# A change to a kernel

A Trainium2 kernel in raw Bass for eight cores. Each change is traced through the code before it is run; then its result is given, and at the end why.

## The inputs

From the reference program:

~~~python
kernel_name = 'mk_seq_preln_d1_jaxref_2048_b43df5'
~~~

The reference program's inputs, by name, type and shape, before any split over the cores:

~~~text
L0_attn_x: float32 [4, 4096, 2048]
L0_attn_Wq: float32 [2048, 2048]
L0_attn_bq: float32 [2048]
L0_attn_Wk: float32 [2048, 2048]
L0_attn_bk: float32 [2048]
L0_attn_Wv: float32 [2048, 2048]
L0_attn_bv: float32 [2048]
L0_attn_Wo: float32 [2048, 2048]
L0_attn_bo: float32 [2048]
L0_ffn_w_gate: float32 [8192, 2048]
L0_ffn_w_up: float32 [8192, 2048]
L0_ffn_w_down: float32 [2048, 8192]
~~~

## The kernel

This version passes the check below. Parts that the changes do not touch are left out, as marked.

~~~python
import numpy as np
from contextlib import ExitStack
import concourse.bass as bass
import concourse.mybir as mybir
from concourse.bass_utils import run_bass_kernel_spmd
F32 = mybir.dt.float32
BF16 = mybir.dt.bfloat16
FP8 = mybir.dt.float8e4
I32 = mybir.dt.int32
AF = mybir.ActivationFunctionType
ALU = mybir.AluOpType
AX = mybir.AxisListType
D = 2048
S = 4096
NH = 16
DH = 128
DF = 8192
OWN = 2048
NIC = D // 128
NW_OWN = OWN // 512
NW_KV = S // 512
NKB = S // 128
TWO_PI = 2.0 * np.pi
CH = float(np.round(TWO_PI * 2 ** 11) * 2.0 ** -11)
CM = float(np.round((TWO_PI - CH) * 2 ** 25) * 2.0 ** -25)
CL = float(np.round((TWO_PI - CH - CM) * 2 ** 39) * 2.0 ** -39)
CR = float(np.float32(TWO_PI - CH - CM - CL))
IH = float(np.float32(1.0 / TWO_PI))
IL = float(np.float32(1.0 / TWO_PI - IH))
PH = float(np.float32(np.pi / 2))
PM2 = float(np.float32(np.pi / 2 - PH))
PL2 = float(np.float32(np.pi / 2 - PH - PM2))
PIM = float(np.nextafter(np.float32(np.pi), np.float32(0.0)))
MAGIC = float(3 * 2 ** 51)
RND = float(3 * 2 ** 22)
SCALE = float(np.float32(1.0 / np.sqrt(128.0)))
class _RInst:
    __slots__ = ("incs",)
    def __init__(self):
        self.incs = []
    def then_inc(self, sem, val=1):
        self.incs.append((sem, val))
        return self
class Rec:
    FUSE = ("tensor_tensor", "tensor_scalar", "scalar_tensor_tensor", "tensor_copy",
            "tensor_reduce", "reciprocal", "memset", "activation")
    def __init__(self, name):
        self.name = name
        self.ops = []
        self.seen = {}
    def _op(self, meth, *a, **k):
        inst = _RInst()
        self.ops.append((meth, a, k, inst))
        return inst
    def __getattr__(self, meth):
        if meth.startswith("_") or meth in ("name", "ops", "seen", "replay"):
            raise AttributeError(meth)
        return lambda *a, **k: self._op(meth, *a, **k)
    def replay(self, eng):
        held = None
        for meth, a, k, inst in self.ops:
            if meth == "wait_ge":
                if held is not None:
                    eng.wait_ge(*held)
                held = a
                continue
            fuse = held is not None and meth in self.FUSE and "accum_out" not in k
            if held is not None and not fuse:
                eng.wait_ge(*held)
            real = getattr(eng, meth)(*a, **k)
            if fuse:
                real.wait_op(held[0], held[1], "sem-ge")
            held = None
            for sem, val in inst.incs:
                real.then_inc(sem, val)
        if held is not None:
            eng.wait_ge(*held)
class Sem:
    def __init__(self, h, name):
        self.h = h
        self.name = name
        self.v = 0
    def inc(self, inst, n=1):
        inst.then_inc(self.h, n)
        self.v += n
        return self.v
def build_program(upto=99):
    nc = bass.Bass("TRN2", target_bir_lowering=False)
    d_xkv = nc.dram_tensor("xkv", [S, D], F32, kind="ExternalInput")
    d_WqT = nc.dram_tensor("WqT", [D, D], F32, kind="ExternalInput")
    d_WkT = nc.dram_tensor("WkT", [D, D], F32, kind="ExternalInput")
    d_WvT = nc.dram_tensor("WvT", [D, D], F32, kind="ExternalInput")
    d_WoT = nc.dram_tensor("WoT", [D, D], F32, kind="ExternalInput")
    d_bqT = nc.dram_tensor("bqT", [128, NH], F32, kind="ExternalInput")
    d_bkT = nc.dram_tensor("bkT", [128, NH], F32, kind="ExternalInput")
    d_bqS = nc.dram_tensor("bqS", [128, NH], F32, kind="ExternalInput")
    d_bkS = nc.dram_tensor("bkS", [128, NH], F32, kind="ExternalInput")
    d_bvb = nc.dram_tensor("bvb", [128, D], F32, kind="ExternalInput")
    d_bob = nc.dram_tensor("bob", [128, D], F32, kind="ExternalInput")
    d_wgT = nc.dram_tensor("wgT", [D, DF], F32, kind="ExternalInput")
    d_wuT = nc.dram_tensor("wuT", [D, DF], F32, kind="ExternalInput")
    d_wdT = nc.dram_tensor("wdT", [DF, D], F32, kind="ExternalInput")
    d_qpos = nc.dram_tensor("qpos", [1, OWN], F32, kind="ExternalInput")
    d_pos = nc.dram_tensor("pos", [1, NKB + 128], F32, kind="ExternalInput")
    d_kpos = nc.dram_tensor("kpos", [128, NKB], F32, kind="ExternalInput")
    d_jcol = nc.dram_tensor("jcol", [128, 1], F32, kind="ExternalInput")
    d_sgn = nc.dram_tensor("sgn", [128, 1], F32, kind="ExternalInput")
    d_ident = nc.dram_tensor("ident", [128, 128], F32, kind="ExternalInput")
    d_out = nc.dram_tensor("out", [OWN, D], F32, kind="ExternalOutput")
    d_xlnkv = nc.dram_tensor("xlnkv", [S, D], BF16)
    d_qT = nc.dram_tensor("qTd", [D, OWN], BF16)
    d_kT = nc.dram_tensor("kTd", [D, S], BF16)
    d_v = nc.dram_tensor("vd", [NH, 128, NKB, 128], BF16)
    d_x1 = nc.dram_tensor("x1d", [OWN, D], F32)
    d_xint = nc.dram_tensor("xintd", [OWN, D], BF16)
    d_h = nc.dram_tensor("hd", [NW_OWN, DF // 512, 128, 2048], F32)
    d_w0 = nc.dram_tensor("w0d", [16, 128, 1024], FP8)
    d_wdt = nc.dram_tensor("wdtd", [4, 8, 128, 4096], FP8)
    Y = Rec("sync")
    T = Rec("tensor")
    V = Rec("vector")
    Sc = Rec("scalar")
    G = Rec("gpsimd")
    RECS = [Y, T, V, Sc, G]
    st = ExitStack()
    sems = []
    def mksem(name):
        s = Sem(st.enter_context(nc.semaphore(name)), name)
        sems.append(s)
        return s
    sT = mksem("sT")
    sV = mksem("sV")
    sS = mksem("sS")
    sG = mksem("sG")
    dm = {n: mksem("d_" + n) for n in
          ["misc", "x0", "x1", "xt0", "xt1", "w0", "st0", "st1", "q0", "q1",
           "kv0", "kv1", "c0", "c1", "h0", "h1", "o0", "o1", "p0", "p1",
           "g0", "g1", "u0", "u1", "dd0", "dd1", "wr0", "wr1", "wr2", "tn0",
           "tn1", "wa0", "wa1", "wb0", "wb1", "gx0", "gx1", "gs0", "gs1", "gi",
           "W0", "W1", "W2", "xl0", "xl1", "xl2", "ls0", "ls1", "bv", "bv1", "bv2", "kv2", "kv3", "tw", "ts", "vs0", "vs1", "vs2", "vs3",
           "r0", "r1", "r2"] + [f"t{w}" for w in range(8)]}
    def wait(rec, *toks):
        for sem, val in toks:
            if val > rec.seen.get(sem.name, 0):
                rec.seen[sem.name] = val
                rec.wait_ge(sem.h, val)
    def barrier_all():
        for r in RECS:
            wait(r, *[(s, s.v) for s in sems])
    sb = lambda name, shape, dt: st.enter_context(nc.sbuf_tensor(name, shape, dt))
    g_ones_row = sb("g_ones_row", [1, 128], F32)
    g_ones_col = sb("g_ones_col", [128, 1], F32)
    g_ident = sb("g_ident", [128, 128], BF16)
    g_sxinv = sb("g_sxinv", [128, NW_OWN * 4], F32)
    g_rec127 = sb("g_rec127", [128, 1], F32)
    g_hamax = sb("g_hamax", [128, NW_OWN * 4], F32)
    wstats = {}
    for mi in range(3):
        wstats[mi] = (sb(f"p4a_swn{mi}", [128, 1], F32),
                      sb(f"p4a_tau{mi}", [128, 1], F32),
                      sb(f"p4a_ntau{mi}", [128, 1], F32))
    pA = st.enter_context(ExitStack())
    sbA = lambda name, shape, dt: pA.enter_context(nc.sbuf_tensor(name, shape, dt))
    g_mask2 = sbA("g_mask2", [128, 256], BF16)
    g_onesb = sbA("g_onesb", [128, 128], BF16)
    g_negB = sbA("g_negB", [128, NH], F32)
    p01 = st.enter_context(ExitStack())
    sb01 = lambda name, shape, dt: p01.enter_context(nc.sbuf_tensor(name, shape, dt))
    g_sel = sb01("g_sel", [128, 31], BF16)
    g_nB = sb01("g_nB", [128, 4], F32)
# ... lines 171 to 180 left out
    big = [st.enter_context(nc.psum_tensor(f"big{i}", [128, 1024], F32)) for i in range(2)]
    pb = [big[i // 2][:, (i % 2) * 512:(i % 2 + 1) * 512] for i in range(4)]
    pb += [st.enter_context(nc.psum_tensor(f"pb{i}", [128, 512], F32))[:] for i in (4, 5)]
    prel = [(sT, 0)] * 8
    def vop(meth, *a, **k):
        wait(V, (sV, sV.v))
        return sV.inc(getattr(V, meth)(*a, **k))
    def sop(meth, *a, **k):
        wait(Sc, (sS, sS.v))
        return sS.inc(getattr(Sc, meth)(*a, **k))
    def gop(meth, *a, **k):
        wait(G, (sG, sG.v))
        return sG.inc(getattr(G, meth)(*a, **k))
    def top(meth, *a, **k):
        return sT.inc(getattr(T, meth)(*a, **k))
    gop("memset", g_ones_row[:], 1.0)
    gop("memset", g_ones_col[:], 1.0)
    gop("memset", g_onesb[:], 1.0)
    gop("memset", g_sel[:], 0.0)
    gop("memset", g_sel[:, 15:16], 1.0)
    gop("memset", g_Bd[:], 0.0)
    gop("memset", g_c10k[:], 10000.0)
    gop("memset", g_c127[:], 127.0)
    gop("memset", g_sxinv[:], 0.0)
    memtok = (sG, sG.v)
    def mean_of(mi, col, bank, free, tot):
        b_swn, b_tau, b_ntau = wstats[mi]
        wait(T, (sV, sV.v), free)
        top("matmul", bank[0:1, 0:1], col, g_ones_col[:], start=True, stop=True)
        wait(V, (sT, sT.v))
        vop("tensor_scalar", tot[:], bank[0:1, 0:1], 1.0 / (D * DF), 1e-5, ALU.mult, ALU.max)
        wait(T, (sV, sV.v))
        top("matmul", bank[:, 0:1], g_ones_row[:], tot[:], start=True, stop=True)
        wait(V, (sT, sT.v))
        vop("tensor_scalar", b_swn[:], bank[:, 0:1], -1.0, None, ALU.mult)
        vop("tensor_scalar", b_tau[:], bank[:, 0:1], 0.5, None, ALU.mult)
        vop("tensor_scalar", b_ntau[:], bank[:, 0:1], -0.5, None, ALU.mult)
    with ExitStack() as p1:
        sb1 = lambda name, shape, dt: p1.enter_context(nc.sbuf_tensor(name, shape, dt))
        banks = pb + [p1.enter_context(nc.psum_tensor(f"p1b{i}", [128, 512], F32))[:]
# ... lines 221 to 227 left out
        lnS = sb1("p1_lnS", [128, 3 * 32], F32)
        wcol = sb1("p1_wcol", [128, 64], F32)
        wtot = sb1("p1_wtot", [128, 6], F32)
        wa_tot = sb1("p1_watot", [1, 1], F32)
        wat = [R1[:, 4096 + i * 1024:5120 + i * 1024] for i in range(2)]
        posr = W0f[0:1, 1792:1952]
        qposr = vo[0][0:1, 0:256].bitcast(F32)
        xsem = [dm["xl0"], dm["xl1"], dm["xl2"]]
        x7 = xT[7][:].bitcast(F32)
        xb = [R1[:, 0:2048], R1[:, 2048:4096], x7[:, 0:2048]]
        lnb = [R1[:, 4096:5120].bitcast(BF16), x7[:, 2048:3072].bitcast(BF16)]
        NEARLY = 28
        xslot = [b % 3 if b < NEARLY else b % 2 for b in range(NKB)]
        lslot = [b % 2 if b < NEARLY else 0 for b in range(NKB)]
        def x_load(b):
            xsem[xslot[b]].inc(Sc.dma_start(xb[xslot[b]], d_xkv.ap()[b * 128:(b + 1) * 128, :]),
                               16)
        def x_load_after(b):
            later = [c for c in range(b + 1, NKB) if xslot[c] == xslot[b]]
            if later:
                x_load(later[0])
        for b in range(3):
            x_load(b)
        for ap_d, t_s in [(d_jcol, g_jcol), (d_sgn, g_sgn), (d_bqT, g_bqT), (d_bkT, g_bkT),
                          (d_bqS, g_bqS), (d_bkS, g_bkS), (d_kpos, g_kpos)]:
            dm["misc"].inc(Y.dma_start(t_s[:], ap_d.ap()), 16)
        dm["misc"].inc(Y.dma_start(qposr, d_qpos.ap()[0:1, 0:128]), 16)
        bvsem = [dm["bv"], dm["bv1"], dm["bv2"], dm["bv2"]]
        bvbuf = {0: R1[:, 5120:5632], 1: R1[:, 5632:6144], 2: bvt[:], 3: bvt[:]}
        def bv_load(g, *frees):
            wait(Y, *frees)
            bvsem[g].inc(Y.dma_start(bvbuf[g], d_bvb.ap()[:, g * 512:(g + 1) * 512]), 16)
            return (bvsem[g], bvsem[g].v)
        bvtok = {g: bv_load(g) for g in range(2)}
        misctok = (dm["misc"], dm["misc"].v)
        wld = [dm["W0"], dm["W1"], dm["W2"]]
        wtok = {}
        KQ = [(k, g) for k in ("k", "q") for g in range(8)]
        WV = [W0f, W1f, W2f, W1f]
        WSRC = {"v": d_WvT, "k": d_WkT, "q": d_WqT}
# ... lines 268 to 273 left out
        def W_load(u, *frees):
            wait(G, *frees)
            cw = 512 if u[0] == "v" else 256
            for part in range(4):
                src = WSRC[u[0]].ap()[part * 512:(part + 1) * 512,
                                      u[1] * cw:(u[1] + 1) * cw].rearrange(
                    "(c p) o -> p c o", p=128)
                dst = wbuf[u][:, part * 4 * cw:(part + 1) * 4 * cw].rearrange(
                    "p (c o) -> p c o", c=4)
                wsm[u].inc(G.dma_start(dst, src), 16)
            wtok[u] = (wsm[u], wsm[u].v)
# ... lines 285 to 290 left out
        wait(T, (sV, sV.v), memtok)
        top("matmul", banks[7][:, 0:1], g_ones_row[:], g_c127[:], start=True, stop=True)
        wait(T, misctok)
        top("matmul", banks[6][:, 0:128], g_ones_row[:], qposr, start=True, stop=True)
        wait(V, (sT, sT.v), misctok)
        vop("tensor_copy", g_rec127[:], banks[7][:, 0:1])
# ... lines 297 to 305 left out
        def ln_stats(b):
            sl = xslot[b]
            st3 = lnS[:, (b % 3) * 32:(b % 3 + 1) * 32]
            wait(V, (xsem[sl], xsem[sl].v))
            for i in range(4):
                sV.inc(V.bn_stats(st3[:, i * 6:(i + 1) * 6], xb[sl][:, i * 512:(i + 1) * 512]))
            vop("bn_aggr", st3[:, 24:26], st3[:, 0:24])
            vop("tensor_scalar", st3[:, 26:27], st3[:, 25:26], 1e-5, None, ALU.add)
            wait(Sc, (sV, sV.v))
            sop("activation", st3[:, 27:28], st3[:, 26:27], AF.Ln)
            sop("activation", st3[:, 28:29], st3[:, 27:28], AF.Exp, bias=0.0, scale=-0.5)
            return (sS, sS.v)
# ... lines 318 to 358 left out
        x7free = {w: [] for w in range(NW_KV)}
        vsem = [dm["vs0"], dm["vs1"], dm["vs2"], dm["vs3"]]
        vfree = [None] * 4
        nbank = [0]
# ... lines 363 to 408 left out
        items = []
        for mi, (wd, Rr, Cc) in enumerate([(d_wgT, D, DF), (d_wuT, D, DF)]):
            for ti in range(Rr // 128):
                for c in range(Cc // 1024):
                    items.append((mi, wd.ap()[ti * 128:(ti + 1) * 128, c * 1024:(c + 1) * 1024]))
        wsem = [dm["wb0"], dm["wb1"]]
        wfree = [(sV, sV.v)] * 2
        wi = [0]
        wpend = []
        def wa_load():
            k = wi[0]
            if k >= len(items):
                return
            wi[0] += 1
            sl = k % 2
            wait(Y, wfree[sl])
            wsem[sl].inc(Y.dma_start(wat[sl], items[k][1]), 16)
            wpend.append((k, (wsem[sl], wsem[sl].v)))
        def wa_reduce():
            if not wpend:
                return
            k, tok = wpend.pop(0)
            sl = k % 2
            j = k % 64
            if sl == 0:
                wait(V, tok, *([wcoltok[0]] if j == 0 and k else []))
                sV.inc(V.tensor_reduce(wcol[:, j // 2:j // 2 + 1], wat[sl], AX.X, ALU.add,
                                       apply_absolute_value=True))
                wfree[sl] = (sV, sV.v)
            else:
                wait(Sc, tok, *([wcoltok[0]] if j == 1 and k > 1 else []))
                sS.inc(Sc.activation(wat[sl], wat[sl], AF.Abs,
                                     accum_out=wcol[:, 32 + j // 2:33 + j // 2]))
                wfree[sl] = (sS, sS.v)
            if j == 63:
                wait(V, (sS, sS.v), (sV, sV.v))
                vop("tensor_reduce", wtot[:, k // 64:k // 64 + 1], wcol[:], AX.X, ALU.add)
                wcoltok[0] = (sV, sV.v)
            wa_load()
        wcoltok = [None]
        def wa_step():
            wa_reduce()
        wa_load()
        wa_load()
        tt = [W0f[:, i * 320:(i + 1) * 320] for i in range(4)]
        tsm = W0f[:, 1280:1344]
        ttab = W0f[:, 1344:1664]
        tbase = W0f[:, 1664:1792]
        wait(Y, vlast[0])
        dm["misc"].inc(Y.dma_start(posr, d_pos.ap()), 16)
        postok = (dm["misc"], dm["misc"].v)
        hi, lo, w1, w2 = tt
        NT = NKB + 128
        def tables():
# ... lines 463 to 469 left out
            wait(T, (sV, sV.v), bankfree[bk], postok)
            top("matmul", banks[bk][:, 0:1], g_ones_row[:], tsm[0:1, 1:2], start=True, stop=True)
            top("matmul", banks[bk][:, 128:128 + NT], g_ones_row[:], posr, start=True,
                stop=True)
            wait(Sc, (sT, sT.v))
            sop("activation", sm(2), banks[bk][:, 0:1], AF.Identity)
# ... lines 476 to 515 left out
        def table_block(b, which):
            sinP, cosP = ttab[:, NKB:NT], ttab[:, NT + NKB:2 * NT]
            tab, c0 = (Ctab, 0) if which == 0 else (Stab, 64)
            out = tab[:, b * 128:(b + 1) * 128]
            vop("tensor_scalar", out, cosP, tbase[:, c0 + b:c0 + b + 1], None, ALU.mult)
            vop("scalar_tensor_tensor", out, sinP, tbase[:, c0 + 32 + b:c0 + 33 + b], out,
                ALU.mult, ALU.add)
        bvtok[2] = bv_load(2, vfree[2], vfree[3])
        for g in (2, 3):
# ... lines 525 to 527 left out
            for b in range(NKB):
                v_unit(b, g)
                wa_step()
                if g == 2 and b == 0:
                    tables()
                if b > 0:
# ... lines 534 to 576 left out
        def square():
            i, kind, h, w, nw, rtok, dtok = sqq.pop(0)
            e3 = i % 3
            wait(Sc, rtok, sqfree[e3])
            sS.inc(Sc.activation(sq[e3], ro[e3], AF.Square))
            rofree[e3] = [dtok, (sS, sS.v)]
            normq.append((i, kind, h, w, nw, (sS, sS.v)))
        def norm():
# ... lines 585 to 592 left out
            if w == nw - 1:
                wait(V, (sT, sT.v))
                nm = nmk if kind == "k" else nmq
                vop("tensor_reduce", nm[0:16, h:h + 1], pN[0:16, :], AX.X, ALU.max)
                pNfree[0] = (sV, sV.v)
        i = 0
# ... lines 599 to 601 left out
        for gi, u in enumerate(KQ):
            kind, g = u
            wb = wbuf[u]
            nw = NW_KV if kind == "k" else NW_OWN
            if gi + 1 < len(KQ):
                W_load(KQ[gi + 1], vend if gi == 0 else wlast[gi - 1])
            for hh in range(2):
                h = g * 2 + hh
                for w in range(nw):
# ... lines 611 to 626 left out
                    ropeq.append((i, kind, h, w, nw, qtok, bk))
                    if len(ropeq) > 1:
                        rope_tail()
                    if len(sqq) > 1:
                        square()
                    if len(normq) > 1:
                        norm()
                    wa_step()
# ... lines 635 to 642 left out
        while wpend:
            wa_reduce()
        wait(V, (sS, sS.v))
        for mi in range(2):
            vop("tensor_tensor", wtot[:, 2 * mi:2 * mi + 1], wtot[:, 2 * mi:2 * mi + 1],
                wtot[:, 2 * mi + 1:2 * mi + 2], ALU.add)
            mean_of(mi, wtot[:, 2 * mi:2 * mi + 1], banks[mi], bankfree[mi], wa_tot)
        identf = R1[:, 4096:4224]
        wait(V, identtok, *wfree)
        vop("tensor_copy", identf, g_ident[:])
        wait(T, (sV, sV.v), *[bankfree[b] for b in (3, 4)])
        for j, nm in enumerate((nmk, nmq)):
            sT.inc(T.transpose(banks[3 + j][:, 0:128], nm, identf))
            wait(V, (sT, sT.v))
            vop("tensor_reduce", g_nB[0:16, j:j + 1], banks[3 + j][0:16, 0:16], AX.X, ALU.max)
        wait(Sc, (sV, sV.v))
        sop("activation", g_nB[0:16, 0:2], g_nB[0:16, 0:2], AF.Ln)
# ... lines 660 to 666 left out
        wait(T, (sV, sV.v), bankfree[5])
        top("matmul", banks[5][:, 0:NH], ones128, g_Bd[:], start=True, stop=True)
        wait(V, (sT, sT.v))
        vop("tensor_copy", g_negB[:], banks[5][:, 0:NH])
# ... lines 671 to 674 left out
    NTB = OWN // 128
    with ExitStack() as p2:
        p2l = ExitStack()
        p2r = ExitStack()
        sb2 = lambda name, shape, dt: p2l.enter_context(nc.sbuf_tensor(name, shape, dt))
        sb3 = lambda name, shape, dt: p2r.enter_context(
            nc.sbuf_tensor(name, shape, dt, side="right"))
        sbk = lambda name, shape, dt: p2.enter_context(
            nc.sbuf_tensor(name, shape, dt, side="right"))
        pb67 = [st.enter_context(nc.psum_tensor(f"p2b{i}", [128, 512], F32)) for i in (6, 7)]
        psum_s, psum_o = pb67
        ctxp = [pb[4], pb[5]]
        x1b = [sbk(f"p2_x1{i}", [128, D], F32) for i in range(2)]
        xib = sbk("p2_xi", [128, D], BF16)
        bst = sbk("p2_bst", [128, 24], F32)
        bag = [sbk(f"p2_bag{i}", [128, 2], F32) for i in range(2)]
        rs = [sbk(f"p2_rs{i}", [128, 1], F32) for i in range(2)]
        cw = [sbk(f"p2_cw{i}", [128, 1], F32) for i in range(6)]
        wsum = sbk("p2_wsum", [128, 1], F32)
        wmean = sbk("p2_wmean", [128, 1], F32)
        g_bob = sb3("p2_bob", [128, D], F32)
        xres = [sb3(f"p2_xr{i}", [128, D], F32) for i in range(2)]
        Wosb = sb3("p2_Wo", [128, NIC * D], BF16)
        ctxT1 = sb3("p2_ctxT1", [128, NH * 512], BF16)
        ctxT = [sb2("p2_ctxT0", [128, NH * 512], BF16), ctxT1]
        qTb = [sb2(f"p2_qT{i}", [128, 512], BF16) for i in range(3)]
        kvR = sb2("p2_kv", [128, 18432], BF16)
        NEB = 4
        LAG = 3
        Eb = [sb2(f"p2_E{i}", [128, 1024], BF16) for i in range(NEB)]
        rinv = sb2("p2_rinv", [128, 512], F32)
        twf = sb2("p2_twf", [128, 1024], F32)
        twp = sb2("p2_twp", [128, 1024], BF16)
        two = sb2("p2_two", [128, 1024], FP8)
        dm["misc"].inc(Y.dma_start(g_bob[:], d_bob.ap()), 16)
        bobtok = (dm["misc"], dm["misc"].v)
        WP = 512
        NWA = 2
        wat = [sb2(f"p2_wa{i}", [128, WP], F32) for i in range(NWA)]
        wcol = sb2("p2_wcol", [128, 32], F32)
        wtot = sb2("p2_wtot", [128, DF * D // (128 * WP * 32)], F32)
        wasem = [dm["wb0"], dm["wb1"]]
        wafree = [None, None]
        waq = [(ti, c) for ti in range(DF // 128) for c in range(D // WP)]
        wapend = []
        wan = [0]
        def wa_load():
            if waq:
                ti, c = waq.pop(0)
                sl = wan[0] % 2
                if wafree[sl]:
                    wait(Sc, wafree[sl])
                wasem[sl].inc(Sc.dma_start(wat[sl][:], d_wdT.ap()[ti * 128:(ti + 1) * 128,
                                                                 c * WP:(c + 1) * WP]), 16)
                wapend.append((wan[0], (wasem[sl], wasem[sl].v)))
                wan[0] += 1
        def wa_reduce():
            if wapend:
                k, tok = wapend.pop(0)
                wait(V, tok)
                j = k % 32
                if j == 0:
                    wait(V, (sV, sV.v))
                sV.inc(V.tensor_reduce(wcol[:, j:j + 1], wat[k % 2][:], AX.X, ALU.add,
                                       apply_absolute_value=True))
                wafree[k % 2] = (sV, sV.v)
                if j == 31:
                    vop("tensor_reduce", wtot[:, k // 32:k // 32 + 1], wcol[:], AX.X, ALU.add)
        wsem = dm["w0"]
        for part in range(4):
            rows = d_WoT.ap()[part * 512:(part + 1) * 512, :].rearrange(
                "(c p) o -> p c o", p=128)
            dst3 = Wosb[:, part * 4 * D:(part + 1) * 4 * D].rearrange(
                "p (c o) -> p c o", c=4)
            wsem.inc(G.dma_start(dst3, rows), 16)
        hsem = [dm["kv0"], dm["kv1"], dm["xt0"], dm["kv2"], dm["kv3"]]
        heads = [(t, h) for t in range(NW_OWN) for h in range(NH)]
        htok = {}
        hdone = {}
        LAST3 = 3 * NH - 1
        def kv_of(n):
            if n <= LAST3:
                b = (n % 3) * 6144
                return kvR[:, b:b + 3072], kvR[:, b + 3072:b + 6144], n % 3
            b = ((n - LAST3 - 1) % 2) * 8192
            return kvR[:, b:b + 4096], kvR[:, b + 4096:b + 8192], 3 + (n - LAST3 - 1) % 2
        def load_head(n):
            if n >= len(heads):
                return
            t, h = heads[n]
            kt, vt, sl = kv_of(n)
            if n > LAST3 + 2:
                wait(Y, hdone[n - 2])
            elif n > LAST3:
                wait(Y, hdone[n - 2], hdone[n - 3])
            elif n >= 3:
                wait(Y, hdone[n - 3])
            if n >= 3:
                wait(Y, hdone[n - 3])
            W = 1024 * (t + 1)
            hsem[sl].inc(Y.dma_start(qTb[n % 3][:], d_qT.ap()[h * 128:(h + 1) * 128,
                                                            t * 512:(t + 1) * 512]), 16)
            hsem[sl].inc(Y.dma_start(kt[:, :W], d_kT.ap()[h * 128:(h + 1) * 128, :W]), 16)
            hsem[sl].inc(Y.dma_start(
                vt[:, :W], d_v.ap()[h].rearrange("p k d -> p (k d)")[:, :W]), 16)
            htok[n] = (hsem[sl], hsem[sl].v)
        load_head(0)
        load_head(1)
        load_head(2)
        wa_load()
        wa_load()
        def pairs_of(t):
            diag = [(8 * t + j, 8 * t + 4 + j, j * 128) for j in range(4)]
            return diag + [(2 * i, 2 * i + 1, None) for i in range(4 * t)]
        scfree = [(sS, 0), (sS, 0)]
        Efree = [None] * NEB
        sumfree = [(sS, 0)]
        ctxfree = [(sV, 0), (sV, 0)]
        ctxTfree = [None, None]
        ctxdone = {}
        wofree = {}
        xsem = [dm["gx0"], dm["gx1"]]
        x1sem = [dm["gs0"], dm["gs1"]]
        xisem = dm["gi"]
        xrfree = [(sV, 0), (sV, 0)]
        x1free = [[], []]
        xifree = []
        xistored = {}
        xrtok = {}
        vq = []
        def xr_load(tb):
            if tb >= NTB:
                return
            sl = tb % 2
            r = ((tb // 4) * 8 + tb % 4) * 128
            wait(G, xrfree[sl])
            xsem[sl].inc(G.dma_start(xres[sl][:], d_xkv.ap()[r:r + 128, :]), 16)
            tok = (xsem[sl], xsem[sl].v)
            def add_bo():
                wait(V, tok, bobtok)
                xrtok[tb] = (sV, vop("tensor_tensor", xres[sl][:], xres[sl][:], g_bob[:],
                                     ALU.add))
            return add_bo
        def ln2(tb):
# ... lines 819 to 823 left out
            def store_x1():
                wait(G, (sV, sV.v))
                x1sem[sl].inc(G.dma_start(d_x1.ap()[tb * 128:(tb + 1) * 128, :], x1[:]), 16)
            def stats(i):
                def f():
                    if i == 0:
                        store_x1()
                    vop("bn_stats", bst[:, i * 6:(i + 1) * 6], x1[:, i * 512:(i + 1) * 512])
                return f
            def aggr():
                vop("bn_aggr", bag[sl][:], bst[:])
                vop("tensor_scalar", rs[sl][:], var, 1e-5, None, ALU.add)
                wait(Sc, (sV, sV.v))
                sop("activation", rs[sl][:], rs[sl][:], AF.Ln)
                sop("activation", rs[sl][:], rs[sl][:], AF.Exp, bias=0.0, scale=-0.5)
            def fmax():
                vop("tensor_reduce", mx, x1[:], AX.X, ALU.max)
            def fmin():
                vop("tensor_reduce", mn, x1[:], AX.X, ALU.min)
            def cols():
                vop("tensor_tensor", a, mx, mean, ALU.subtract)
                vop("tensor_tensor", b, mean, mn, ALU.subtract)
                vop("tensor_tensor", a, a, b, ALU.max)
                wait(V, (sS, sS.v))
                vop("tensor_tensor", a, a, rs[sl][:], ALU.mult)
                vop("tensor_scalar", a, a, 1e-5, None, ALU.max)
                vop("tensor_scalar", g_sxinv[:, tb:tb + 1], a, g_rec127[:], None, ALU.mult)
                vop("reciprocal", b, g_sxinv[:, tb:tb + 1])
                vop("tensor_tensor", s6, rs[sl][:], b, ALU.mult)
                vop("tensor_tensor", s7, mean, s6, ALU.mult)
                vop("tensor_scalar", s7, s7, -1.0, None, ALU.mult)
            def scale():
                wait(V, (x1sem[sl], x1sem[sl].v))
                vop("tensor_scalar", x1[:], x1[:], s6, s7, ALU.mult, ALU.add)
            def rnd():
                wait(V, *xifree)
                vop("tensor_scalar", xib[:], x1[:], RND, -RND, ALU.add, ALU.add)
                x1free[sl] = [(sV, sV.v)]
                wait(G, (sV, sV.v))
                xisem.inc(G.dma_start(d_xint.ap()[tb * 128:(tb + 1) * 128, :], xib[:]), 16)
                xifree[:] = [(xisem, xisem.v)]
                xistored[tb] = (xisem, xisem.v)
            return [stats(0), stats(1), stats(2), stats(3), aggr, fmax, fmin, cols, scale, rnd]
        def wo_group(w, g, bank):
            tbl, dmc = g // 4, g % 4
            tb = w * 4 + tbl
            def mm(c):
                def f():
                    if c == 0:
                        wait(T, (wsem, wsem.v), ctxdone[(w, NH - 1)])
                        if bank in wofree:
                            wait(T, wofree[bank])
                    m = T.matmul(WOB[bank],
                                 ctxT[w % 2][:, c * 512 + tbl * 128:c * 512 + (tbl + 1) * 128],
                                 Wosb[:, c * D + dmc * 512:c * D + (dmc + 1) * 512],
                                 start=(c == 0), stop=(c == NH - 1))
                    if c == NH - 1:
                        sT.inc(m)
                        if g == 15:
                            ctxTfree[w % 2] = (sT, sT.v)
                        evac()
                return f
            def evac():
                if tb not in xrtok:
                    pend.pop(tb)()
                wait(V, (sT, sT.v), xrtok[tb], *(x1free[tb % 2] if dmc == 0 else []))
                vop("tensor_tensor", x1b[tb % 2][:, dmc * 512:(dmc + 1) * 512], WOB[bank],
                    xres[tb % 2][:, dmc * 512:(dmc + 1) * 512], ALU.add)
                wofree[bank] = (sV, sV.v)
                if dmc == 3:
                    xrfree[tb % 2] = (sV, sV.v)
                    vq.extend(ln2(tb))
                    nxt = xr_load(tb + 2)
                    if nxt:
                        pend[tb + 2] = nxt
            return [mm(c) for c in range(NH)]
        WOB = {0: psum_o[:], 1: pb[0], 2: pb[1], 3: pb[2], 4: pb[3]}
        pend = {0: xr_load(0), 1: xr_load(1)}
        fillq = []
        steps = []
        for n, (t, h) in enumerate(heads):
            pl = pairs_of(t)
            for i, pr in enumerate(pl):
                steps.append((n, t, h, i, len(pl), pr))
        done = []
        epi = []
        def consume(g):
            n, t, h, i, np_, (ka, kb, c0) = steps[g]
            vt = kv_of(n)[1]
            e = g % NEB
            cx = ctxp[n % 2]
            wait(T, done[g])
            if i == 0:
                wait(T, ctxfree[n % 2])
            for half, kk in enumerate((ka, kb)):
                lo = c0 or 0
                T.matmul(cx[:, lo:512], vt[:, kk * 128:(kk + 1) * 128],
                         Eb[e][:, half * 512 + lo:(half + 1) * 512],
                         start=(i == 0 and half == 0), stop=(i == np_ - 1 and half == 1))
            if i == 0:
                wait(T, sumfree[0])
            for half in range(2):
                lo = c0 or 0
                m = T.matmul(psum_s[:, lo:512], g_onesb[:],
                             Eb[e][:, half * 512 + lo:(half + 1) * 512],
                             start=(i == 0 and half == 0), stop=(i == np_ - 1 and half == 1))
            sT.inc(m)
            Efree[e] = (sT, sT.v)
            if i == np_ - 1:
                hdone[n] = (sT, sT.v)
                epi.append((n, t, h, (sT, sT.v)))
        def epilogue():
            n, t, h, tok = epi.pop(0)
            r = rinv
            wait(Sc, tok)
            wait(Sc, ctxfree[(n + 1) % 2])
            sop("activation", r[:], psum_s[:], AF.Identity)
            sumfree[0] = (sS, sS.v)
            wait(V, (sS, sS.v))
            vop("reciprocal", r[:], r[:])
            if h == 0 and ctxTfree[t % 2]:
                wait(V, ctxTfree[t % 2])
            vop("tensor_tensor", ctxT[t % 2][:, h * 512:(h + 1) * 512], ctxp[n % 2], r[:],
                ALU.mult)
            ctxfree[n % 2] = ctxdone[(t, h)] = (sV, sV.v)
            if n + 3 <= LAST3:
                load_head(n + 3)
            elif n >= LAST3 - 1:
                load_head(n + 2)
# ... lines 953 to 957 left out
        def tern0(j, step):
            wT, tau, ntau = ((d_wgT, tau_g, ntau_g), (d_wuT, tau_u, ntau_u))[j % 2]
            grp = j // 2
            if step == 0:
                if twfree[0]:
                    wait(Sc, twfree[0])
                dm["tw"].inc(Sc.dma_start(
                    twf[:].rearrange("p (c o) -> p c o", c=2),
                    wT.ap()[grp * 256:(grp + 1) * 256, 0:512].rearrange(
                        "(c p) o -> p c o", p=128)), 16)
            elif step == 1:
                wait(V, (dm["tw"], dm["tw"].v))
                vop("tensor_scalar", twp[:], twf[:], tau[:], None, ALU.is_gt)
            else:
# ... lines 972 to 976 left out
                wait(G, (sV, sV.v))
                dm["ts"].inc(G.dma_start(d_w0.ap()[j], two[:]), 16)
                tstok[0] = (dm["ts"], dm["ts"].v)
        for g in range(len(steps) + LAG):
            if g < len(steps):
                n, t, h, i, np_, (ka, kb, c0) = steps[g]
                if t == NW_OWN - 1 and 1 <= h <= 8 and i % 8 in (0, 4, 6):
                    tern0(2 * (h - 1) + i // 8, (0, 4, 6).index(i % 8))
                kt = kv_of(n)[0]
                if t > 0 and h > 0 and i == 0:
                    fillq.extend(wo_group(t - 1, h - 1, 0))
                    if h == NH - 1:
                        fillq.extend(wo_group(t - 1, 15, 0))
                if i == 0:
                    fillrate = -(-len(fillq) // np_)
                bank = big[g % 2]
                wait(T, scfree[g % 2])
                if i == 0:
                    wait(T, htok[n])
                lo = c0 or 0
                for half, kk in enumerate((ka, kb)):
                    m = T.matmul(bank[:, half * 512 + lo:(half + 1) * 512],
                                 kt[:, kk * 128:(kk + 1) * 128],
                                 qTb[n % 3][:, lo:512], start=True, stop=True)
                sT.inc(m)
                e = g % NEB
                wait(Sc, (sT, sT.v))
                if Efree[e]:
                    wait(Sc, Efree[e])
                src = bank[:].rearrange("p (b q) -> p b q", b=2)[:, :, lo:512]
                dst = Eb[e][:].rearrange("p (b q) -> p b q", b=2)[:, :, lo:512]
                sop("activation", dst, src, AF.Exp, bias=g_negB[:, h:h + 1], scale=SCALE)
                scfree[g % 2] = (sS, sS.v)
                etok = (sS, sS.v)
                if c0 is not None:
                    md = Eb[e][:].rearrange("p (b q) -> p b q", b=2)[:, :, c0:c0 + 128]
                    wait(V, etok)
                    vop("tensor_tensor", md, md, g_mask2[:].rearrange("p (b q) -> p b q", b=2),
                        ALU.mult)
                    etok = (sV, sV.v)
                done.append(etok)
                for _ in range(fillrate):
                    if fillq:
                        fillq.pop(0)()
            if g >= LAG:
                consume(g - LAG)
            if epi:
                epilogue()
            if g % 5 in (1, 3):
                wa_reduce()
            if g % 5 in (2, 4):
                wa_load()
            if vq and (g >= len(steps) or steps[g][5][2] is None):
                vq.pop(0)()
        while wapend:
            wa_reduce()
            wa_load()
        vop("tensor_reduce", wsum[:], wtot[:], AX.X, ALU.add)
        wsumtok = (sV, sV.v)
        wofree.update({b: scfree[0] for b in (1, 2)})
        wofree.update({b: scfree[1] for b in (3, 4)})
        attn = [(s, s.v) for s in (sT, sS, sV)] + [tstok[0]]
        p2l.close()
        pA.close()
        NFW = DF // 512
        NTOK = OWN // 128
        pbx = pb + [p[:] for p in pb67]
        p4 = st.enter_context(ExitStack())
        sb4 = lambda name, shape, dt: p4.enter_context(nc.sbuf_tensor(name, shape, dt))
        ones128 = sb4("p4_ones", [128, 128], F32)
        identf = sb4("p4_identf", [128, 128], F32)
        diag = [sb4(f"p4_diag{i}", [128, 128], F32) for i in range(4)]
        hacc = sb4("p4_hacc", [128, OWN], F32)
        colg = sb4("p4_colg", [128, NTOK], F32)
        colu = sb4("p4_colu", [128, NTOK], F32)
        p4f = ExitStack()
        sbf = lambda name, shape, dt: p4f.enter_context(nc.sbuf_tensor(name, shape, dt))
        wgt = [sbf("p4_wgt0", [128, NIC * 512], FP8)]
        wut = [sbf("p4_wut0", [128, NIC * 512], FP8)]
        xiT = [sbf(f"p4_xiT{w}", [128, NIC * 512], BF16) for w in range(2)]
        Cg = sbf("p4_Cg", [128, OWN], F32)
        for e in (Y, G, V, Sc):
            wait(e, *attn)
        for j in range(16):
            ob = (wgt, wut)[j % 2][0]
            dm["dd1"].inc(Y.dma_start(ob[:, (j // 2) * 1024:(j // 2 + 1) * 1024], d_w0.ap()[j]),
                          16)
        w0tok = (dm["dd1"], dm["dd1"].v)
        gop("memset", ones128[:], 1.0)
        gop("memset", hacc[:], 0.0)
        hacctok = (sG, sG.v)
        vop("tensor_copy", identf[:], g_ident[:])
        xts = [dm["xt1"], dm["h0"], dm["x0"], dm["x1"]]
        xtok = {}
        def xi_load(w):
            wait(Y, xistored[4 * w + 3])
            for ic in range(NIC):
                xts[w].inc(Y.dma_start(
                    xiT[w][:, ic * 512:(ic + 1) * 512],
                    d_xint.ap()[w * 512:(w + 1) * 512, ic * 128:(ic + 1) * 128],
                    transpose=True), 16)
            xtok[w] = (xts[w], xts[w].v)
        def row_prep(col):
            for b in range(4):
                vop("tensor_scalar", diag[b][:], identf[:], col[:, b:b + 1], None, ALU.mult)
        def row_mm(bank, free):
            wait(T, (sV, sV.v), hacctok, free)
            for b in range(4):
                m = T.matmul(pbx[bank][:, b * 128:(b + 1) * 128], ones128[:], diag[b][:],
                             start=True, stop=True)
            sT.inc(m)
        def gate_row(w, bank):
            wait(V, (sT, sT.v))
            vop("tensor_copy", Cg[:, w * 512:(w + 1) * 512], pbx[bank][:])
        def gate_cols(w):
            c = slice(w * 4, w * 4 + 4)
            vop("tensor_scalar", colg[:, c], g_sxinv[:, c], swn_g[:], None, ALU.mult)
            vop("tensor_scalar", colu[:, c], g_sxinv[:, c], swn_u[:], None, ALU.mult)
            row_prep(colg[:, c])
        xi_load(0)
        xi_load(1)
        for g in range(16):
            if g % 4 == 0 and g < 12:
                gate_cols(g // 4)
            for f in wo_group(3, g, g % 5):
                f()
            if g % 4 == 1 and g < 12:
                row_mm(4 + (g // 4) % 2, (sV, sV.v))
            if g % 4 == 2 and g < 12:
                gate_row(g // 4, 4 + (g // 4) % 2)
            if g == 5:
                wait(T, wsumtok, sumfree[0], hacctok)
                top("matmul", psum_s[:, 0:1], ones128[:], wsum[:], start=True, stop=True)
            if g == 6:
                wait(V, (sT, sT.v))
                vop("tensor_scalar", wmean[:], psum_s[:, 0:1], 1.0 / (D * DF), 1e-5, ALU.mult,
                    ALU.max)
                vop("tensor_scalar", swn_d[:], wmean[:], -1.0, None, ALU.mult)
# ... lines 1115 to 1121 left out
        sbr = lambda name, shape, dt: p2r.enter_context(
            nc.sbuf_tensor(name, shape, dt, side="right"))
        if True:
            xiT += [sbr(f"p4_xiT{w}", [128, NIC * 512], BF16) for w in (2, 3)]
            wfb = [sbr(f"p4_wf{i}", [128, 2048], F32) for i in range(3)]
# ... lines 1127 to 1138 left out
            wlfree = [None] * 3
            wsem = [dm["p0"], dm["p1"]]
            wdfree = [None, None]
            job = [0]
            def w_load(src, k):
                sl = k % 3
                if wlfree[sl]:
                    wait(Y, wlfree[sl])
                wlsem[sl].inc(Y.dma_start(wfb[sl][:].rearrange("p (c o) -> p c o", c=src.shape[1])
                                          if len(src.shape) == 3 else wfb[sl][:], src), 16)
                return (wlsem[sl], wlsem[sl].v)
            def tern_a(k, ltok, tau):
                wait(V, ltok, (sV, sV.v))
                vop("tensor_scalar", wpb[:], wfb[k % 3][:], tau[:], None, ALU.is_gt)
            def tern_b(k, out, ntau, free):
                if free:
                    wait(V, free)
                vop("scalar_tensor_tensor", out, wfb[k % 3][:], ntau[:], wpb[:],
                    ALU.is_lt, ALU.subtract, saturate=False)
                wlfree[k % 3] = (sV, sV.v)
            def stripe_jobs(fw):
                slf = fw % 2
                jobs = []
                for grp in range(4):
                    for wT, ob, tau, ntau in [(d_wgT, wgt[slf], tau_g, ntau_g),
                                              (d_wuT, wut[slf], tau_u, ntau_u)]:
                        src = wT.ap()[grp * 512:(grp + 1) * 512,
                                      fw * 512:(fw + 1) * 512].rearrange(
                            "(c p) o -> p c o", p=128)
                        jobs.append((src, ob[:, grp * 2048:(grp + 1) * 2048], tau, ntau,
                                     None))
                return jobs
            def down_jobs(fw):
                jobs = []
                for ti in range(fw * 4, fw * 4 + 4):
                    jobs.append((d_wdT.ap()[ti * 128:(ti + 1) * 128, :], wdb[ti % 2][:],
                                 tau_d, ntau_d, ti))
                return jobs
            queue = []
            loaded = []
            def feed_load():
                if queue:
                    k = job[0]
                    job[0] += 1
                    j = queue.pop(0)
                    loaded.append((k, j, w_load(j[0], k)))
            stripefree = [None, None]
            def tern_first():
                k, (src, out, tau, ntau, ti), ltok = loaded[0]
                tern_a(k, ltok, tau)
            def tern_second(fw):
                k, (src, out, tau, ntau, ti), ltok = loaded.pop(0)
                free = wdfree[ti % 2] if ti is not None else stripefree[fw % 2]
                tern_b(k, out, ntau, free)
                vt = (sV, sV.v)
                feed_load()
                if ti is not None:
                    wait(Y, vt)
                    for dmc in range(4):
                        wsem[ti % 2].inc(Y.dma_start(
                            d_wdt.ap()[dmc, ti // 8, :, (ti % 8) * 512:(ti % 8 + 1) * 512],
                            wdb[ti % 2][:, dmc * 512:(dmc + 1) * 512]), 16)
                    wdfree[ti % 2] = (wsem[ti % 2], wsem[ti % 2].v)
                return vt
            bankfree = {b: (sV, sV.v) for b in range(8)}
# ... lines 1204 to 1213 left out
            def row_max():
                e, w, tok = late.pop(0)
                ha = hacc[:, w * 512:(w + 1) * 512]
                wait(V, tok, accfree[w])
                sV.inc(V.tensor_tensor(ha, ha, abb[e][:], ALU.max))
                abfree[e] = accfree[w] = (sV, sV.v)
            for fw in range(NFW):
# ... lines 1221 to 1223 left out
                queue += down_jobs(fw)
                while queue and len(loaded) < 3:
                    feed_load()
                units = [(fs, w) for fs in range(4) for w in range(NW_OWN)]
                if fw == 0:
                    units.sort(key=lambda u: u[1])
                if True:
                    for fs, w in units:
                        i = n[0]
                        n[0] += 1
                        while vq and i < 12:
                            vq.pop(0)()
                            if len(vq) % 3 == 0:
                                break
                        if fw == 0 and w3 is not None and not vq:
                            if w3 == 0:
                                xi_load(3)
# ... lines 1241 to 1273 left out
                        if late:
                            row_max()
                        if loaded and (fw > 0 or i >= 4):
                            tern_first()
                        h = hb[i % 3]
# ... lines 1279 to 1289 left out
                        late.append((e, w, (sS, sS.v)))
                        if loaded and (fw > 0 or i >= 4):
                            isdown = loaded[0][1][4] is not None
                            vt = tern_second(fw + 1)
                            if not isdown:
# ... lines 1295 to 1301 left out
    with ExitStack() as p5:
        sbd = lambda name, shape, dt: p5.enter_context(nc.sbuf_tensor(name, shape, dt))
# ... lines 1304 to 1338 left out
        QG = [(w, g) for w in range(NW_OWN) for g in range(16)]
        ql = []
        def q_load(k):
            if k >= len(QG):
                return
            w, g = QG[k]
            sl = k % 3
            if lfree[sl]:
                wait(Y, lfree[sl])
            lsem[sl].inc(Y.dma_start(hst[sl][:], d_h.ap()[w, g]), 16)
            ql.append((lsem[sl], lsem[sl].v))
# ... lines 1350 to 1366 left out
        def wd_load(k):
            if k >= len(wq):
                return
            w, dmc, c = wq[k]
            sl = k % 3
            if wdfree2[sl]:
                wait(Y, wdfree2[sl])
            wdsem[sl].inc(Y.dma_start(wds[sl][:], d_wdt.ap()[dmc, c]), 16)
            wl.append((wdsem[sl], wdsem[sl].v))
# ... lines 1376 to 1441 left out
def _finalize(nc, st, RECS):
    with nc.Block() as block:
        block.sync(lambda e: RECS[0].replay(e))
        block.tensor(lambda e: RECS[1].replay(e))
        block.vector(lambda e: RECS[2].replay(e))
        block.scalar(lambda e: RECS[3].replay(e))
        block.gpsimd(lambda e: RECS[4].replay(e))
    st.close()
    return nc
def build(upto=99):
    nc, st, RECS = build_program(upto)
    return _finalize(nc, st, RECS)
def own_index(par):
    return np.concatenate([np.arange(128 * g, 128 * (g + 1)) for g in range(par, NKB, 2)])
def kv_index(par):
    blocks = []
    for t in range(NW_OWN):
        for q in (par, 1 - par):
            blocks += [8 * t + 2 * j + q for j in range(4)]
    return np.concatenate([np.arange(128 * g, 128 * (g + 1)) for g in blocks])
def host_inputs(inputs):
# ... lines 1463 to 1469 left out
    bv = np.asarray(inputs["L0_attn_bv"], np.float32)
# ... lines 1471 to 1490 left out
    jcol = np.tile(np.arange(64, dtype=np.float32), 2).reshape(128, 1)
# ... lines 1492 to 1508 left out
def kernel(**inputs):
    in_maps = host_inputs(inputs)
    nc = build()
    res = run_bass_kernel_spmd(nc, in_maps, core_ids=list(range(8)))
    out = np.empty((4, S, D), np.float32)
    for c in range(8):
        b, par = c // 2, c % 2
        out[b, own_index(par)] = np.asarray(res.results[c]["out"])
    return out
~~~

## The check

Each version is built for the chip and then run in the instruction-level simulator with its race detector on. The run must end, and the outputs must be finite and agree with the reference within bounds. A version can fail by a data race, a semaphore race, a deadlock, NaN or inf, wrong values, a read of memory that it has not written, or a refusal by the build. The simulator fills memory that was never written with NaN and refuses most reads of bytes that still belong to an earlier tile.

## Change 1, to the kernel above

~~~diff
--- before.py
+++ after.py
@@ -137,7 +137,7 @@
            "kv0", "kv1", "c0", "c1", "h0", "h1", "o0", "o1", "p0", "p1",
            "g0", "g1", "u0", "u1", "dd0", "dd1", "wr0", "wr1", "wr2", "tn0",
            "tn1", "wa0", "wa1", "wb0", "wb1", "gx0", "gx1", "gs0", "gs1", "gi",
-           "W0", "W1", "W2", "xl0", "xl1", "xl2", "ls0", "ls1", "bv", "bv1", "bv2", "kv2", "kv3", "tw", "ts", "vs0", "vs1", "vs2", "vs3",
+           "W0", "W1", "W2", "xl0", "xl1", "xl2", "ls0", "ls1", "bv", "bv1", "bv2", "kv2", "kv3", "tw", "ts", "wg0", "wg1", "wg2", "vs0", "vs1", "vs2", "vs3",
            "r0", "r1", "r2"] + [f"t{w}" for w in range(8)]}
     def wait(rec, *toks):
         for sem, val in toks:
@@ -706,47 +706,42 @@
         twf = sb2("p2_twf", [128, 1024], F32)
         twp = sb2("p2_twp", [128, 1024], BF16)
         two = sb2("p2_two", [128, 1024], FP8)
-        dm["misc"].inc(Y.dma_start(g_bob[:], d_bob.ap()), 16)
-        bobtok = (dm["misc"], dm["misc"].v)
         WP = 512
-        NWA = 2
+        NWA = 3
         wat = [sb2(f"p2_wa{i}", [128, WP], F32) for i in range(NWA)]
-        wcol = sb2("p2_wcol", [128, 32], F32)
-        wtot = sb2("p2_wtot", [128, DF * D // (128 * WP * 32)], F32)
-        wasem = [dm["wb0"], dm["wb1"]]
-        wafree = [None, None]
+        wacc = sb2("p2_wacc", [128, WP], F32)
+        wasem = [dm["wg0"], dm["wg1"], dm["wg2"]]
+        wafree = [None] * NWA
         waq = [(ti, c) for ti in range(DF // 128) for c in range(D // WP)]
         wapend = []
         wan = [0]
         def wa_load():
             if waq:
                 ti, c = waq.pop(0)
-                sl = wan[0] % 2
+                sl = wan[0] % NWA
                 if wafree[sl]:
-                    wait(Sc, wafree[sl])
-                wasem[sl].inc(Sc.dma_start(wat[sl][:], d_wdT.ap()[ti * 128:(ti + 1) * 128,
-                                                                 c * WP:(c + 1) * WP]), 16)
+                    wait(G, wafree[sl])
+                wasem[sl].inc(G.dma_start(wat[sl][:], d_wdT.ap()[ti * 128:(ti + 1) * 128,
+                                                                c * WP:(c + 1) * WP]), 16)
                 wapend.append((wan[0], (wasem[sl], wasem[sl].v)))
                 wan[0] += 1
         def wa_reduce():
             if wapend:
                 k, tok = wapend.pop(0)
-                wait(V, tok)
-                j = k % 32
-                if j == 0:
-                    wait(V, (sV, sV.v))
-                sV.inc(V.tensor_reduce(wcol[:, j:j + 1], wat[k % 2][:], AX.X, ALU.add,
-                                       apply_absolute_value=True))
-                wafree[k % 2] = (sV, sV.v)
-                if j == 31:
-                    vop("tensor_reduce", wtot[:, k // 32:k // 32 + 1], wcol[:], AX.X, ALU.add)
+                wait(G, tok)
+                gop("scalar_tensor_tensor", wacc[:], wat[k % NWA][:], 0.0, wacc[:],
+                    ALU.abs_max, ALU.add)
+                wafree[k % NWA] = (sG, sG.v)
+        gop("memset", wacc[:], 0.0)
         wsem = dm["w0"]
-        for part in range(4):
-            rows = d_WoT.ap()[part * 512:(part + 1) * 512, :].rearrange(
-                "(c p) o -> p c o", p=128)
-            dst3 = Wosb[:, part * 4 * D:(part + 1) * 4 * D].rearrange(
-                "p (c o) -> p c o", c=4)
-            wsem.inc(G.dma_start(dst3, rows), 16)
+        wopart = [0]
+        def wo_load(parts):
+            for _ in range(parts):
+                if wopart[0] < 16:
+                    part = wopart[0]
+                    wopart[0] += 1
+                    wsem.inc(G.dma_start(Wosb[:, part * D:(part + 1) * D],
+                                         d_WoT.ap()[part * 128:(part + 1) * 128, :]), 16)
         hsem = [dm["kv0"], dm["kv1"], dm["xt0"], dm["kv2"], dm["kv3"]]
         heads = [(t, h) for t in range(NW_OWN) for h in range(NH)]
         htok = {}
@@ -781,8 +776,8 @@
         load_head(0)
         load_head(1)
         load_head(2)
-        wa_load()
-        wa_load()
+        dm["misc"].inc(Y.dma_start(g_bob[:], d_bob.ap()), 16)
+        bobtok = (dm["misc"], dm["misc"].v)
         def pairs_of(t):
             diag = [(8 * t + j, 8 * t + 4 + j, j * 128) for j in range(4)]
             return diag + [(2 * i, 2 * i + 1, None) for i in range(4 * t)]
@@ -1022,16 +1017,19 @@
                 consume(g - LAG)
             if epi:
                 epilogue()
-            if g % 5 in (1, 3):
-                wa_reduce()
-            if g % 5 in (2, 4):
+            if g < 64 and g % 4 == 3:
+                wo_load(1)
+            if g >= 64 and g % 2 == 0:
+                if len(wapend) == NWA:
+                    wa_reduce()
                 wa_load()
             if vq and (g >= len(steps) or steps[g][5][2] is None):
                 vq.pop(0)()
         while wapend:
             wa_reduce()
             wa_load()
-        vop("tensor_reduce", wsum[:], wtot[:], AX.X, ALU.add)
+        wait(V, (sG, sG.v))
+        vop("tensor_reduce", wsum[:], wacc[:], AX.X, ALU.add)
         wsumtok = (sV, sV.v)
         wofree.update({b: scfree[0] for b in (1, 2)})
         wofree.update({b: scfree[1] for b in (3, 4)})
~~~

### Trace

1. Hunks in order.
- Semaphore list: adds `wg0`, `wg1`, `wg2`.
- Phase 2 setup: the `g_bob` load moves after the three `load_head` calls. `NWA` goes 2→3. `wcol` and `wtot` go; `wacc` [128,512] F32 comes.
- `wa_load` moves from Sc to G with `wg*`. `wa_reduce` moves from V to G as `scalar_tensor_tensor`. A memset of `wacc` is added.
- The Wo load becomes `wo_load`, 16 parts of 128 rows.
- The two early `wa_load()` calls go.
- Main loop: `wo_load(1)` for `g < 64`, `g % 4 == 3`; reduce and load on even `g >= 64`.
- Tail: V waits sG and reduces `wacc` into `wsum`.

2. Semaphores. The `dm` list held 70 names and now holds 73, plus 4 engine ones makes 77, under the 256 that the Trainium skill gives in its overview. The names `wg0..2` are new. `wb0/wb1` keep their phase 1 use only.

3. Space, in bytes per partition.
- Right side: `x1b` 16384, `xib` 4096, small ones 152, `g_bob` 8192, `xres` 16384, `Wosb` 65536, `ctxT1` 16384: 127128.
- Left: `ctxT0` 16384, `qTb` 3072, `kvR` 36864, `Eb` 8192, `rinv` 2048, `twf` 4096, `twp` 2048, `two` 1024, `wat` 6144, `wacc` 2048: 81920.
- Printed globals: 512+4+256+64+4+64+36+512+256+64 = 1772.
- Sum 210820 against about 208 KiB, so about 2,000 remain. Printed `p01` tensors are 62 and 16 bytes; the tensors in lines 171 to 180 appear as [128,1] or [128,16..32] columns, a few hundred bytes even if still open. The total fits, narrowly, with alignment of the small tensors as the remaining doubt.

4. Does `wo_load` put the same bytes in the same places? Before, chunk c of part p was rows `p*512 + c*128` at column `(4p+c)*D`. Now part k is rows `k*128` at column `k*D`. With k = 4p+c these agree. F32 to BF16 is a casting DMA, which belongs on GpSimd, and it is issued there.

5. Are all 16 parts issued before the first reader takes its token? Trips g = 3, 7, ..., 63 give 16 calls. Steps for t=0 number 16 heads × 4 pairs = 64. The t=1 heads have 8 pairs, so h=1, i=0 is g = 72, where `fillq.extend(wo_group(0, 0, 0))` first occurs. `wait(T, (wsem, wsem.v), ...)` is evaluated when `mm(0)` runs, so the value covers all sixteen parts. All sixteen share one semaphore, but only the full total is waited for, which needs every part landed. The groups of w=3 run before `wsem` is rebound to `[dm["p0"], dm["p1"]]`. Closed.

6. `g_bob`. `bobtok` is taken right after its DMA. `load_head` does not touch `misc`. The only reader is `add_bo` with `wait(V, tok, bobtok)`, called from `evac`, at g ≥ 72. The name is bound by then.

7. The wat ring. Even g from 64: g=64, 66, 68 load k=0, 1, 2 into slots 0, 1, 2. At g=70 `len(wapend) == NWA`, so item 0 is reduced, `wafree[0]` = sG, and k=3 loads slot 0 after `wait(G, wafree[0])`. In a middle trip, item k−3 is reduced just before k reuses its slot. Each slot has its own semaphore, and the next DMA on it is issued after G has waited the former value, so no two fills share a count.

8. Last trips. `waq` has 64×4 = 256 entries. Steps are 64+128+192+256 = 640, g runs to 642, and even values from 64 number 290. Load 256 happens at g = 64+2·255 = 574. At g=576 item 253 is reduced, leaving two, and the equality is false from then on. Items 254 and 255 are consumed by `while wapend`. All 256 are summed once, so the count matches `1.0 / (D * DF)`.

9. The arithmetic. `(wat abs_max 0.0) add wacc` gives |w| + wacc. `gop("memset", wacc[:], 0.0)` writes all 512 columns first, and every `gop` waits sG, so the in-place chain is ordered. Output and inputs share partitions, so each Q7 core reads its own. 256 additions of fp32 per column and then 512 columns give the same mean apart from rounding. `wsum` [128,1] is written by V as before.

10. Is the instruction legal on GpSimd? All three operands are SBUF F32 and none is PSUM. The Trainium skill shows two-input elementwise work on GPSIMD but does not say whether `scalar_tensor_tensor` with `abs_max` is accepted there. Nothing printed refuses it; this stays open. In replay the wait recorded just before the instruction is fused onto it; `memset` on G already takes that route.

11. Port sharing with VectorE only blocks one side, per the Trainium skill's SBUF page. It delays descriptors and does not corrupt data.

12. Removed waits. Sc formerly waited on sV through `wafree`. Does any Sc write rely on that? The Exp into `Eb[e]` waits `Efree[e]`, a T value whose matmul waited `done[g]`, the mask's sV. The `rinv` write waits `ctxfree[(n + 1) % 2]`, the previous head's V multiply. The ln2 activations follow `wait(Sc, (sV, sV.v))`. The `twf` load waits `twfree[0]`, whose setting line is left out and untouched. V's removed waits were on its own count and on the loads; its remaining `vop` calls wait sV themselves.

13. G's neighbours. `store_x1`, `xr_load`, the `xisem` stores and the tern0 stores each carry their own waits. Could the new blocking `wait(G, tok)` close a cycle? Each wait names a value already recorded as incremented, so following waits always goes to earlier records. The order is acyclic.

14. First touch of `wacc` and `wat` over phase 1 memory. Lines 671 to 674 are left out. G already wrote `Wosb` and `xres` right after them, but in other addresses; which waits those lines give G is unseen, and no fault is charged to them.

15. Reuse after `p2l.close()`. `wait(V, (sG, sG.v))` precedes the final reduce, so its sV value covers every G reduce, and each of those covered its DMA. `attn` takes sV afterwards, and Y, G, V and Sc wait it. T writes only PSUM and reads `ones128` after `hacctok`. The overlay is ordered through V.

16. Weighing. No certain fault was met. The riskiest new access is the overlay of `wacc` and `wat` by the phase 4 tiles, closed by `wait(V, (sG, sG.v))` ahead of `attn`. The ring reuse is closed by `wait(G, wafree[sl])`. What could still spoil it is a build refusal of `abs_max` in `scalar_tensor_tensor` on GpSimd, or the margin near 2 KiB. The forecast is a pass.

Verdict before the run: it passes the check (chance of passing: 77 in 100).

### Result

The version was refused by the build.

~~~text
ValueError: I-37733: Engine Pool is invalid for TensorScalarPtr instruction. Must be DVE. A scalar_tensor_tensor runs only on the Vector engine (DVE), and the compiler refuses the program. Use nc.vector.scalar_tensor_tensor
  line 1451, in build: return _finalize(nc, st, RECS)
  line 1446, in _finalize: block.gpsimd(lambda e: RECS[4].replay(e))
  line 1446, in <lambda>: block.gpsimd(lambda e: RECS[4].replay(e))
  line 70, in replay: real = getattr(eng, meth)(*a, **k)
~~~

## Trying a fix

Step 10 left this open: `wa_reduce` records `gop("scalar_tensor_tensor", ...)`, and replay at line 70 meets `Engine Pool is invalid for TensorScalarPtr instruction`. The sum can stay on GpSimd through `tensor_tensor` alone, as |w| + wacc = max(wacc + w, wacc - w). No other `gop` slips.

~~~diff
--- before.py
+++ after.py
@@ -730,6 +730,9 @@
                 k, tok = wapend.pop(0)
                 wait(G, tok)
-                gop("scalar_tensor_tensor", wacc[:], wat[k % NWA][:], 0.0, wacc[:],
-                    ALU.abs_max, ALU.add)
+                wt = wat[k % NWA][:]
+                gop("tensor_tensor", wacc[:], wacc[:], wt, ALU.subtract)
+                gop("tensor_tensor", wt, wt, wt, ALU.add)
+                gop("tensor_tensor", wt, wt, wacc[:], ALU.add)
+                gop("tensor_tensor", wacc[:], wacc[:], wt, ALU.max)
                 wafree[k % NWA] = (sG, sG.v)
         gop("memset", wacc[:], 0.0)
~~~

The four operations turn `wacc` into wacc - w, `wt` into wacc + w, and keep the larger. Each `gop` waits for sG, and `wafree` follows the last read. No space is added; one more rounding per addition is small beside the mean. Remaining risks are an overlay of phase 1 memory that the refusal hid, whose ordering rests on left-out lines, and ternary values close to the threshold. A pass is likelier than not. Chance of passing: 77 in 100.

The patched version was refused by the build.

~~~text
AssertionError: tensor_tensor on nc.gpsimd: max with in0 dt.float32, in1 dt.float32 and out dt.float32 has no Pool-engine datapath: with a floating-point out the Pool engine runs only pow, or add, subtract and mult on floating-point inputs (neuron-cc: NCC_IBIR766 "the Pool engine only supports pow/add/subtract/mult for float TensorTensor", or NCC_IXCG966 / NCC_IXCG083 when in0 is a 32- or 64-bit integer); use nc.vector.tensor_tensor
  line 1454, in build: return _finalize(nc, st, RECS)
  line 1449, in _finalize: block.gpsimd(lambda e: RECS[4].replay(e))
  line 1449, in <lambda>: block.gpsimd(lambda e: RECS[4].replay(e))
  line 70, in replay: real = getattr(eng, meth)(*a, **k)
~~~

### A second try, on top of the first

The first try cured its fault: replay passes the old line and the three added `subtract` and `add` operations, but its fourth, `gop("tensor_tensor", ..., ALU.max)`, is refused. The message allows the Pool engine, with a floating-point out, only pow, or add, subtract and mult. The cause was right and the patch fell short, since `max` has no such datapath. An absolute value therefore has to come from another engine, while the accumulation can stay on GpSimd as `add`. Phase 1 already runs `AF.Abs` in place on ScalarE, so that form is accepted by the build. ScalarE must wait for the load token, GpSimd must wait for the new sS value before its add, and `wafree` must still name the sG value of that add. VectorE stays free of the reduction, and the loads stay on GpSimd.

~~~diff
--- before.py
+++ after.py
@@ -729,10 +729,9 @@
             if wapend:
                 k, tok = wapend.pop(0)
-                wait(G, tok)
                 wt = wat[k % NWA][:]
-                gop("tensor_tensor", wacc[:], wacc[:], wt, ALU.subtract)
-                gop("tensor_tensor", wt, wt, wt, ALU.add)
-                gop("tensor_tensor", wt, wt, wacc[:], ALU.add)
-                gop("tensor_tensor", wacc[:], wacc[:], wt, ALU.max)
+                wait(Sc, tok)
+                sop("activation", wt, wt, AF.Abs)
+                wait(G, (sS, sS.v))
+                gop("tensor_tensor", wacc[:], wacc[:], wt, ALU.add)
                 wafree[k % NWA] = (sG, sG.v)
         gop("memset", wacc[:], 0.0)
~~~

Both instruction forms have already passed replay, Abs in phase 1 and the float add on GpSimd in the last run. The chain load, Sc, G, next load orders both the bytes and the `wg` counts, and each wait names an earlier record, so no cycle forms. The final V wait on sG covers both engines. What remains is the phase 1 overlay behind left-out lines, and rounding near the threshold. Chance of passing: 83 in 100.

The patched version passed the check.

The run confirms that ScalarE's `AF.Abs` and GpSimd's float `add` pass together; the patched version was not run on a chip. The patch cures the fault and gives up part of the offload, since ScalarE now waits for each load and takes its absolute value. "has to come from another engine" is too strong: the message also allows pow. Phase 1's Abs carries `accum_out`, so it was not this form. VectorE still makes the closing `tensor_reduce`.

## Why change 1 failed

One rule refuses change 1 and a second refuses the first try; both are from the messages. A `scalar_tensor_tensor` is accepted only on the Vector engine, and this decides change 1. A `tensor_tensor` with a floating-point output is accepted on the Pool engine only for pow, or for add, subtract and mult on floating-point inputs. `Rec` accepts any method name, so neither call is refused until replay. Before the change `V.tensor_reduce` with `apply_absolute_value=True` did this work on VectorE, out of reach of both rules.

On a chip. The build refuses this version, so no program exists and nothing reaches a chip.

The trace in hindsight. Step 10 met the deciding line and left it open: "Nothing printed refuses it; this stays open." Step 16 named the refusal as a remaining risk, yet forecast a pass. The assumption was that two-input elementwise work on GPSIMD, which the Trainium skill shows for `tensor_tensor`, carries over to the fused three-operand form. The first try repeated the slip one level down: it changed the instruction but took `max` to be as legal there as `add`.

The printed code gave a warning short of proof: every other printed `scalar_tensor_tensor` is issued through `vop`, in `table_block` and `tern_b`, and G otherwise carries memsets and DMAs. The bans themselves had to be known.

Of the counts in steps 5 and 8, the sixteen parts and the 290 even values recount correctly. The space doubt in step 3 is closed by the patched version, which allocates the same tensors and builds. Its pass also bears out the waits of steps 7 and 15, now with ScalarE between each load and its addition, and leaves the order of step 14 without a fault in the check, though the lines that set that order are not printed.

To carry over. When a change moves work from the Vector engine to GpSimd, check each instruction name together with its ALU operation and dtype for legality on Pool, not only its operands: `scalar_tensor_tensor` and a float `tensor_tensor` with `max` are both refused there, and a recorder such as `Rec` hides that until replay.
